# A change to a kernel

A Trainium2 kernel in raw Bass. Each change is traced through the code before it is run; then its result is given, and at the end why.

## The inputs

From the reference program:

~~~python
kernel_name = 'mk_gnn_preln_d4_gnn_r32_470e0b'
~~~

The reference program's inputs, by name, type and shape:

~~~text
x: float32 [3125, 128]
src: int32 [53125]
dst: int32 [53125]
edge_attr_2: float32 [53125, 2]
edge_weight: float32 [53125]
L0_gnn_mW1: float32 [258, 128]
L0_gnn_mb1: float32 [128]
L0_gnn_mW2: float32 [128, 128]
L0_gnn_mb2: float32 [128]
L0_gnn_uW1: float32 [256, 128]
L0_gnn_ub1: float32 [128]
L0_gnn_uW2: float32 [128, 128]
L0_gnn_ub2: float32 [128]
L0_gnn_gamma: float32 [128]
L0_gnn_beta: float32 [128]
L1_gnn_W1: float32 [128, 128]
L1_gnn_b1: float32 [128]
L1_gnn_W2: float32 [128, 128]
L1_gnn_b2: float32 [128]
L2_gnn_W: float32 [128, 128]
L2_gnn_bias: float32 [128]
~~~

## The kernel

This version passes the check below. Parts that the changes do not touch are left out, as marked.

~~~python
import concourse.bass as bass
from concourse import mybir
from contextlib import ExitStack
def gnn_kernel(nc, x_in, src_in, dst_in, ea_in, ew_in, mW1, mb1, mW2, mb2, uW1, ub1, uW2, ub2,
               gamma, beta, W1, b1, W2, b2, W3, b3, out):
    fp32, bf16 = mybir.dt.float32, mybir.dt.bfloat16
    i32, u32, u8 = mybir.dt.int32, mybir.dt.uint32, mybir.dt.uint8
    fp32r = mybir.dt.float32r
    ALU = mybir.AluOpType
    ACT = mybir.ActivationFunctionType
    AX = mybir.AxisListType
    N, D = x_in.shape
# ... lines 13 to 15 left out
    NT = -(-N // 128)
    NP = NT * 128
    NR = N - (NT - 1) * 128
    NC = -(-NT // 4)
    TILES = [list(range(4 * j, min(4 * j + 4, NT))) for j in range(NC)]
    PARTS = 3
    QE = 512
    NQ = -(-E // QE)
    HALO = QE + 112
    QR = E - (NQ - 1) * QE
    QA = NQ // 16 * 16
    PAD_DST = 3135
    WIN = 125
    assert N <= PAD_DST < NP and NQ == 104 and QA == 96
# ... lines 30 to 63 left out
    win_tab = nc.dram_tensor("edge_windows", [ROWS16, 256], i32).ap()
# ... lines 65 to 72 left out
    with ctx:
        def sb(name, shape, dt=fp32):
            return ctx.enter_context(nc.sbuf_tensor(name, shape, dt))
        def sem(name):
            return ctx.enter_context(nc.semaphore(name))
# ... lines 78 to 93 left out
        rs = sb("rs", [128, NT])
        nb = sb("nb", [128, NT])
# ... lines 96 to 117 left out
        w_m1 = sb("w_m1", [128, 2, D])
# ... lines 119 to 197 left out
        pw_i = early[0:NQ, QE:QE + 2 * HALO].bitcast(i32)
        AT = QE + 2 * HALO
        ea_l = early[0:NQ, AT:AT + 2 * QE]
        ea_r = early[0:NQ, AT + 2 * QE:AT + 4 * QE].rearrange("p (i e) -> p i e", i=2)
        dst_b = early[0:NQ, AT + 4 * QE:AT + 4 * QE + QE // 2].bitcast(bf16)
        assert AT + 5 * QE <= 2 * NW * (KCOLS * (1 + PARTS) + 128) + 3 * 32 * NT
        Pst = G
        WE = GROUPS * 128
        win = pair[:, 0:2 * WE].rearrange("p (g e f) -> p g e f", g=GROUPS, f=2)
        win_i = pair[:, 0:2 * WE].bitcast(i32).rearrange("p (g e f) -> p g e f", g=GROUPS, f=2)
        def temp(n):
            return pair[:, (2 + n) * WE:(3 + n) * WE]
        def by_block(a):
            return a.rearrange("p (g e) -> p g e", g=GROUPS)
        Dd, T_a, T_b, T_c, T_d = (temp(n) for n in range(5))
        less = by_block(T_d)[:, :, 0:32]
        NCH = 4 * NQ
        wat = [0]
        def again(words):
            wat[0] += words
            return room[:, wat[0] - words:wat[0]]
        z_iota = again(NP)
        z_oh = again(NP)
        z_G = again(2 * D).rearrange("p (k d) -> p k d", k=2)
        z_R = again(D)
        z_dsti = again(NCH).bitcast(i32)
        z_dstf = again(NCH)
        z_w = again(NCH)
        z_ea = again(2 * NCH).rearrange("p (c i) -> p c i", i=2)
        z_ix = again(2).bitcast(u32)
        z_wc = again(2 * D).rearrange("p (i d) -> p i d", i=2)
        z_mb = again(D)
        z_st = again(2 * 4 * D).rearrange("p (k c) -> p k c", k=2)
        assert wat[0] <= RING * UC * 16 * NT
        ps = ctx.enter_context(nc.psum_tensor("ps", [128, 8 * 512], fp32))
        def bank(j, n=512):
            return ps[:, 512 * j:512 * j + n]
        def block_out(hh):
            return ps[:, 1024 * (2 + hh):1024 * (3 + hh)].rearrange("p (b c) -> p b c", b=NW)
        def q_bank(n):
            at = 256 if 2 <= n < LEAD else 128
            return bank(2 + n % 2)[:, at:at + 128]
        def dense_bank(j):
            return j if j else 7
        def P_row(j):
# ... lines 243 to 248 stand in the diff
        s_ea = sem("ea_loaded")
        s_xc = [sem(f"x_loaded_{k}") for k in range(3)]
        s_wt = sem("weights_loaded")
        s_q125 = sem("window_tail_loaded")
        s_dve = sem("dve_chain")
        s_act = sem("act_chain")
        s_pool = sem("pool_chain")
        s_lst = sem("first_counts_loaded")
        s_prev = sem("dst_before_quad_loaded")
        s_of = sem("quad_of_block")
        s_lg = sem("last_dst_in_psum")
        s_pk = sem("edges_packed")
        s_pst = sem("edge_windows_stored")
        s_sidx = sem("windows_known")
        s_win = sem("windows_gathered")
        s_dr = sem("dst_in_window")
        s_drs = sem("dst_row_stored")
        s_eap = sem("ea_split")
        s_eas = sem("ea_rows_stored")
        s_srcf = sem("src_as_float")
        s_edT = sem("edges_transposed")
        s_edE = sem("edges_by_column")
        s_unp = sem("windows_unpacked")
        s_kmm = sem("keys_transposed")
        s_kev = sem("keys_read")
        s_wp = sem("weight_parts")
        s_whole = sem("edges_counted")
        s_fmm = sem("flag_summed")
        s_flag = sem("flag_known")
        s_zero = sem("sums_zeroed")
        s_deg = sem("degrees_by_block")
        s_dst4 = sem("degrees_stored")
        s_dld = sem("degrees_loaded")
        s_degT = sem("degrees_by_node")
        s_rb = sem("bias_of_sums")
        s_dv = sem("degree_factors")
        s_x0 = sem("h0_and_x_biased")
        LN = range(5)
        s_var = [sem(f"ln{n}_variance") for n in LN]
        s_root = [sem(f"ln{n}_root") for n in LN]
        s_norm = [sem(f"ln{n}_scale") for n in LN]
        s_rows = [sem(f"ln{n}_rows") for n in LN]
        STAGES = ["T0", "P", "Q", "A", "U", "V", "T1", "O1", "T2", "O2", "O3"]
        mm = {n: sem(f"{n}_done") for n in STAGES}
        ev = {n: sem(f"{n}_read") for n in STAGES}
        s_pt = sem("p_rows_stored")
# ... lines 295 to 341 left out
        def width(j):
            return 128 * len(TILES[j])
        def tiles_of(a, j):
            return a[:, TILES[j][0]:TILES[j][-1] + 1, :]
# ... lines 346 to 376 left out
            at = of.index((s, m)) + 1
            return WIDE_SEM[by], (CON if by == "POOL" else 0) + at
        def all_multiplied(s, j):
            return max(place[s][NG * j + i] for i in range(NG)) + 1
        def widen(eng, s, m, copy):
            j, i, n = m // NG, m % NG, place[s][m]
            c = chunk_steps(j)[1]
            if s == 1 and j == 0:
                eng.wait_ge(s_lst, 16)
            else:
                eng.wait_ge(*landed(s, j, 0))
            if n >= 4:
                eng.wait_ge(s_den[s], n - 3)
            of = count_bufs[AT_C[s][j]][:, 0:c, GT * i:GT * i + GT, :].rearrange("p u h c -> p h u c")
            to = wide[n % 4][:, :, 0:32 * c].rearrange("p h (u c) -> p h u c", c=32)
            return copy(to, of)
        def chunk_steps(j):
            return UC * j, min(UC, STEPS - UC * j)
        LOADS = [(1, j, 0) for j in range(1, NC)]
        LOADS += [(2, j, half) for j in range(NC) for half in range(2)][:2 * NC - 1]
        LOADS += [(3, j, 0) for j in range(NC)]
        def landed(*load):
            n = LOADS.index(load)
            return s_ld[n % RING], 32 * (NPC // RING) + 16 * (n // RING + 1)
        NLOADS = 3 + 3 * (-(-(E // 128) // 64)) + 3
        def windows_of(a):
            return bass.AP(a.tensor, a.offset, [list(a.ap[0]), [32, 32], [1, 256]])
        def x_of(j):
            return (s_xc[0], 16) if j == 0 else (s_xc[1], 32) if j < 3 else (s_xc[2], 16 * (NC - 3))
        def load_degrees(eng, r):
            if r == 0:
                eng.wait_ge(s_dst4, 64)
            else:
                eng.dma_start(invb, deg_tab[2:3, 0:NP].to_broadcast([128, NP])).then_inc(s_dld, 16)
                eng.dma_start(aggT, deg_tab[3:4, 0:NP].to_broadcast([128, NP])).then_inc(s_dld, 16)
            for k in range(2):
                eng.dma_start(deg_r[:, k, :], deg_tab[k, 0:NP].rearrange("(t p) -> t p", p=128)).then_inc(s_dld, 16)
        def inv_of(g):
            at = PW * (g % 3) if g < IN_SWEEP else 0
            return inv_p[:, at:at + 128 * len(PIECES[g])]
        def cnt_of(g):
            at = PW * (g % 3) if g < IN_SWEEP else 0
            return cnt_p[:, at:at + 128 * len(PIECES[g])]
        @block.sync
        def _(sp):
# ... lines 422 to 431 stand in the diff
            flat = ea_in.rearrange("e i -> (e i)")
            sp.dma_start(ea_l[0:QA, :], flat[0:QA * 2 * QE].rearrange("(p e) -> p e", e=2 * QE)).then_inc(s_ea, 16)
            sp.wait_ge(s_pad, 7)
            sp.dma_start(ea_l[QA:NQ - 1, :],
# ... lines 436 to 445 stand in the diff
                sp.dma_start(Qr[WIN:WIN + 1, k, :], mb1.rearrange("(a d) -> a d", a=1)).then_inc(s_q125, 16)
            sp.wait_ge(s_dr, 2)
            sp.dma_start(dst_row, dst_b).then_inc(s_drs, 16)
            sp.wait_ge(s_eap, 1)
            sp.dma_start(ea_rows.rearrange("i (q e) -> q i e", e=QE), ea_r).then_inc(s_eas, 16)
            def rows_of_two(q):
                k = q // 2 % (TS // 2)
                sp.dma_start(row_bc[:, 2 * k:2 * k + 2, :],
                             bass.AP(dst_row.tensor, q * QE, [[0, 128], [QE, 2], [1, QE]])).then_inc(s_row[k], 16)
                sp.dma_start(sT[WIN + 1:128, 2 * k:2 * k + 2, :],
                             ea_rows[:, q * QE:(q + 2) * QE].rearrange("i (k e) -> i k e", k=2)).then_inc(s_ear[k], 16)
            def piece_degrees(g):
                n, k = 128 * len(PIECES[g]), g % 3
                at = cols_at(PIECES[g])
                if g >= 3:
                    sp.wait_ge(ev["A"], g - 2 if g < IN_SWEEP else IN_SWEEP)
                sp.dma_start(inv_of(g), deg_tab[2:3, at].to_broadcast([128, n])).then_inc(s_ld[k], 16)
                sp.dma_start(cnt_of(g), deg_tab[0:1, at]).then_inc(s_ld[k], 16)
            sp.wait_ge(s_drs, 16)
# ... lines 465 to 470 stand in the diff
                     (cols[:, 1:2], ub1.rearrange("(p a) -> p a", a=1))]
            for slot, v in ((B_U2, ub2), (B_GA, gamma), (B_BE, beta), (B_L1, b1), (B_L1B, b2), (B_L2, b3)):
                loads.append((bc[:, slot, :], v.rearrange("(a d) -> a d", a=1).to_broadcast([128, D])))
            assert len(loads) == NWT - 2
            for q in range(NQ):
                if 0 <= q - 8 < len(loads):
                    to, of = loads[q - 8]
                    sp.dma_start(to, of).then_inc(s_wt, 16)
                if q % 2 == 1 and q + TS < NQ:
                    sp.wait_ge(s_pre, q + 1)
                    sp.wait_ge(s_sT, q + 1)
                    rows_of_two(q - 1 + TS)
                if q == 49:
                    sp.wait_ge(s_deg, 4)
                    for k in range(4):
                        sp.dma_start(deg_tab[k, :].rearrange("(g p w) -> p g w", g=GROUPS, w=4), degw[:, k, :, :])\
                            .then_inc(s_dst4, 16)
                if q == 30:
                    for k in range(OUTS // 2):
                        sp.wait_ge(s_cst[k], 16 * (UC // OUTS))
                    sp.dma_start(first_c[:, :, :, :].rearrange("p u h c -> p u (h c)"),
                                 cnt_tab[0:UC, :, :].rearrange("u p c -> p u c")).then_inc(s_lst, 16)
                if q == 52:
                    load_degrees(sp, 0)
                    for g in range(3):
                        piece_degrees(g)
                if q > BEGIN and (q - BEGIN) % APART == 2 and 3 <= (q - BEGIN) // APART + 3 < IN_SWEEP:
                    piece_degrees((q - BEGIN) // APART + 3)
                if q == BEGIN + APART * IN_SWEEP - 1:
                    piece_degrees(IN_SWEEP)
                u = q - LAG
                if u >= 0 and u % 2 == 1:
                    k = u // 2 % (OUTS // 2)
                    sp.wait_ge(s_cev, 2 * (u + 1))
                    sp.dma_start(cnt_tab[u - 1:u + 1, :, :].rearrange("u p c -> p u c"),
                                 cnt_out[:, 2 * k:2 * k + 2, :, :].rearrange("p u h c -> p u (h c)")).then_inc(s_cst[k], 16)
                    sp.wait_ge(s_wev, 2 * (u + 1))
                    sp.dma_start(w_tab[u - 1:u + 1, :, :].rearrange("u p c -> p u c"),
                                 w_out[:, 2 * k:2 * k + 2, :, :].rearrange("p u h c -> p u (h c)")).then_inc(s_wst[k], 16)
            def wait_widened(s, j):
                for i in range(NG):
                    sp.wait_ge(*widened(s, NG * j + i))
            def load_counts(s, j):
                u0, c = chunk_steps(j)
                sp.dma_start(count_bufs[AT_C[s][j]][:, 0:c, :, :].rearrange("p u h c -> p u (h c)"),
# ... lines 516 to 556 left out
            def store_out(r):
                for j, tiles in enumerate(TILES):
# ... lines 559 to 571 left out
            with sp.Else():
# ... lines 573 to 576 left out
                for i in range(2):
                    sp.dma_start(z_wc[:, i, :], mW1[2 * D + i:2 * D + i + 1, :].to_broadcast([128, D])).then_inc(z_ld, 16)
# ... lines 579 to 584 left out
                                     allow_slow_non_contiguous=True)\
                            .then_inc(z_ld, 16)
                    sp.dma_start(z_ea[:, c0:c1, :], ea_in[128 * c0:128 * c1, :].rearrange("(c p) i -> p c i", p=128))\
                        .then_inc(z_ld, 16)
                some = E - 128 * whole_c
                for to, of in ((z_dsti, dst_in), (z_w, ew_in)):
                    sp.dma_start(to[0:some, whole_c:whole_c + 1], of[128 * whole_c:E].rearrange("(p c) -> p c", c=1))\
                        .then_inc(z_ld, 16)
                sp.dma_start(z_ea[0:some, whole_c, :], ea_in[128 * whole_c:E, :]).then_inc(z_ld, 16)
                for j in range(NC):
                    c = 4 if j < NC - 1 else NT - 4 * (NC - 1)
                    sp.wait_ge(ev["Q"], j + 1)
                    sp.dma_start(Q_tab[512 * j:512 * j + 128 * c, :].rearrange("(t p) d -> p t d", p=128),
                                 z_st[:, j % 2, 0:128 * c].rearrange("p (t d) -> p t d", d=D)).then_inc(z_qst, 16)
                sp.wait_ge(z_deg, 2)
                sp.dma_start(deg_tab[0:1, 0:NP], ST[0:1, :]).then_inc(s_dst4, 16)
                sp.dma_start(deg_tab[1:2, 0:NP], ST[1:2, :]).then_inc(s_dst4, 16)
                sp.dma_start(deg_tab[2:3, 0:NP], invb[0:1, :]).then_inc(s_dst4, 16)
                sp.dma_start(deg_tab[3:4, 0:NP], aggT[0:1, :]).then_inc(s_dst4, 16)
                sp.wait_ge(s_dst4, 128)
                load_degrees(sp, 1)
                for s, tile, ready in ((2, h, s_rows[2]), (3, h, s_rows[3]), (4, g3, s_rows[4])):
                    sp.wait_ge(ready, seen(s, 1, NC - 1))
                    sp.dma_start(row_tabs[s].rearrange("(t p) d -> p t d", p=128), tile[:, :, :])\
                        .then_inc(z_kst, 16)
                store_out(1)
        @block.gpsimd
        def _(pool):
            links = [0]
            def link(ins):
                links[0] += 1
                ins.then_inc(s_pool, 1)
                pool.wait_ge(s_pool, links[0])
            def count_up(to, pattern, base=0, step=0):
                return pool.iota(to, pattern=pattern, base=base, channel_multiplier=step,
                                 allow_small_or_imprecise_dtypes=True)
            count_up(pio[:, :], [[0, 1]], step=1).then_inc(s_con, 1)
            count_up(pio_i[:, :], [[0, 1]], step=1).then_inc(s_con, 1)
            pool.memset(eps[:, :], EPS).then_inc(s_con, 1)
            link(pool.memset(ident[:, :], 0.0))
            pool.affine_select(out=ident[:, :], in_=ident[:, :], compare_op=ALU.not_equal, fill=1.0, base=0,
                               pattern=[[-1, 128]], channel_multiplier=1).then_inc(s_con, 1)
            count_up(thr[:, :], [[512, GROUPS]], step=4).then_inc(s_con, 1)
            count_up(iota[:, :], [[1, 128]]).then_inc(s_con, 1)
            pool.memset(onesr[:, :], 1.0).then_inc(s_con, 1)
# ... lines 630 to 636 stand in the diff
            for j in range(2):
                normed_rows(j)
            pool.wait_ge(s_w, 48)
# ... lines 640 to 651 stand in the diff
            pool.wait_ge(s_pt, 16 * NC)
            for q in range(NQ):
                if q >= GS:
                    pool.wait_ge(s_pre, q - GS + 1)
                for c in range(4):
                    rows_at(G[:, q % GS, c, :], P_tab, idx[:, q, c:c + 1]).then_inc(s_gat[q % GS], 16)
                if q == 2:
                    pool.wait_ge(s_pst, 32)
                    pool.wait_ge(s_sidx, 1)
                    for g in range(GROUPS):
                        rows_at(win_i[:, g, :, :].rearrange("p e f -> p (e f)"), win_tab, sidx[:, g:g + 1])\
                            .then_inc(s_win, 16)
            def widen_group(s, m):
                widen(pool, s, m, pool.tensor_copy).then_inc(s_con, 1)
            def lo_part(j):
                pool.wait_ge(s_hi, NPC + j + 1)
                pool.tensor_tensor(tiles_of(Hr[:, :, 1, :], j), tiles_of(g3, j), tiles_of(hi_read, j), ALU.subtract)\
                    .then_inc(s_lo, 1)
            pool.wait_ge(s_oh, NQ)
            pool.wait_ge(s_bop, STEPS)
            widen_group(1, 0)
            pool.wait_ge(s_pre, NQ)
            widen_group(1, 1)
            widen_group(1, 2)
            for k in range(OUTS // 2):
                pool.wait_ge(s_cst[k], stored_blocks())
            for m in (3, 5, 6, 7, 4):
                widen_group(1, m)
            for m in range(8, GROUPS_1):
                if widener(1, m) == "POOL":
                    widen_group(1, m)
            for j in range(4):
                lo_part(j)
            pool.wait_ge(s_den[1], GROUPS_1)
            widen_group(3, 0)
            pool.wait_ge(s_den[2], 2 * NC - 3)
            widen_group(3, 1)
            pool.wait_ge(s_den[2], 2 * NC - 2)
            widen_group(3, 2)
            widen_group(3, 3)
            lo_part(4)
            for m in range(4, GROUPS_1):
                if widener(3, m) == "POOL":
                    widen_group(3, m)
            pool.wait_ge(s_flag, 1)
# ... lines 697 to 699 left out
            with pool.Else():
# ... lines 701 to 704 left out
                for s in (1, 2, 3, 4):
                    if s == 1:
                        pool.wait_ge(z_qst, 16 * NC)
                        pool.wait_ge(s_pt, 32 * NC)
# ... lines 709 to 720 left out
        def _(act):
# ... lines 722 to 729 left out
            for tile, array, arrived in edges_in:
                act.dma_start(tile[0:QA, 0:HALO], bass.AP(array.tensor, 0, [[QE, QA], [1, HALO]])).then_inc(arrived, 16)
            for n, (tile, array, arrived) in enumerate(edges_in):
                act.wait_ge(s_pad, n + 1)
                act.dma_start(tile[QA:NQ - 1, 0:HALO], bass.AP(array.tensor, QA * QE, [[QE, NQ - 1 - QA], [1, HALO]]))\
# ... lines 735 to 737 left out
            def root(n, r, parts=TILES):
# ... lines 739 to 743 left out
            def rows(n, r, to, func, source=None, parts=TILES):
                def stage(j):
                    act.wait_ge(s_norm[n], seen(n, r, j))
                    for k, t in enumerate(parts[j]):
                        of = bank(j)[:, 128 * k:128 * k + 128] if source is None else source[:, t, :]
                        last = act.activation(to[:, t, :], of, func, scale=rs[:, t:t + 1], bias=nb[:, t:t + 1])
# ... lines 750 to 759 left out
            def store_P_again(j):
                act.wait_ge(s_pt, 16 * (NC + j))
# ... lines 762 to 765 left out
                act.dma_start(P_tab[512 * j:512 * j + width(j), :].rearrange("(t p) d -> p t d", p=128),
                              to.rearrange("p (t d) -> p t d", d=D)).then_inc(s_pt, 16)
            root(0, 0)(0)
            root(0, 0)(1)
            def store_P(j):
                act.wait_ge(ev["P"], j + 1)
                act.dma_start(P_tab[512 * j:512 * j + width(j), :].rearrange("(t p) d -> p t d", p=128),
                              P_row(j)[:, 0:width(j)].rearrange("p (t d) -> p t d", d=D)).then_inc(s_pt, 16)
# ... lines 774 to 906 left out
            def late_part(r, j):
                for t in TILES[j]:
                    act.activation(h[:, t, :], x[:, t, :], ACT.Relu, scale=rs[:, t:t + 1], bias=nb[:, t:t + 1])
                act.wait_ge(mm["O2"], r * NC + j + 1)
                for t in TILES[j]:
# ... lines 912 to 914 left out
            def scaled_rows(r):
                def stage(j):
                    act.wait_ge(s_norm[4], r * NC + j + 1)
                    for t in TILES[j]:
# ... lines 919 to 969 left out
                pipeline((0, root(4, 1)), (1, scaled_rows(1)))
                for j in range(NC):
                    late_part(1, j)
                again_sums(4)
        @block.vector
        def _(dve):
            links = [0]
            def link(ins):
                links[0] += 1
                ins.then_inc(s_dve, 1)
                dve.wait_ge(s_dve, links[0])
            dve.memset(src_l[QA:NQ, :], 0).then_inc(s_pad, 1)
            dve.memset(dst_l[QA:NQ, :], PAD_DST).then_inc(s_pad, 1)
            dve.memset(w_l[QA:NQ, :], 0.0).then_inc(s_pad, 1)
            dve.memset(prev_i[0:1, :], -1).then_inc(s_pad, 1)
            dve.memset(x[:, NT - 1, :], 0.0).then_inc(s_pad, 1)
            def variance(n, r, source=None, parts=TILES):
                def stage(j):
                    for k, t in enumerate(parts[j]):
                        of = bank(j)[:, 128 * k:128 * k + 128] if source is None else source[:, t, :]
                        last = dve.bn_stats(bn[:, t, :], of)
                    link(last)
                    for t in parts[j]:
                        last = dve.bn_aggr(mv[:, t, :], bn[:, t, :])
                    last.then_inc(s_var[n], 1)
                return stage
            def norm(n, r, by=None, more=(), parts=TILES):
                def stage(j):
                    ts = tiles_at(parts[j])
                    dve.wait_ge(s_root[n], seen(n, r, j))
                    link(dve.reciprocal(rs[:, ts], sd[:, ts]))
                    if by is not None:
                        link(dve.tensor_tensor(rs[:, ts], rs[:, ts], dv[:, by, ts], ALU.mult))
                    last = dve.scalar_tensor_tensor(nb[:, ts], mv[:, ts, 0], -1.0, rs[:, ts], ALU.mult, ALU.mult)
                    if more:
                        link(last)
                    for factor, scale, bias in more:
                        dve.tensor_tensor(scale[:, ts], rs[:, ts], dv[:, factor, ts], ALU.mult)
                        last = dve.tensor_tensor(bias[:, ts], nb[:, ts], dv[:, factor, ts], ALU.mult)
                    last.then_inc(s_norm[n], 1)
                return stage
            dve.memset(sT[96:128, :, :], 1.0).then_inc(s_pad, 1)
            dve.memset(ea_l[QA:NQ, :], 0.0).then_inc(s_pad, 1)
            dve.wait_ge(s_con, 2)
            link(dve.tensor_single_scalar(q8_i[:, :], pio_i[:, :], 3, ALU.arith_shift_right))
# ... lines 1015 to 1023 stand in the diff
            dve.tensor_copy(src_f, src_l).then_inc(s_srcf, 1)
            dve.wait_ge(s_dst, 48)
            link(dve.tensor_copy(dst_f, dst_l))
            dve.wait_ge(s_srcf, 1)
# ... lines 1028 to 1038 stand in the diff
            dve.tensor_copy(prev_f[0:NQ, :], prev_i[0:NQ, 1:2])
            dve.tensor_copy(last16[0:NQ, 0:32], dst_f[:, 15:QE:16])
            dve.wait_ge(s_con, 9)
            dve.tensor_scalar(last16[0:NQ, 32:33], pio[0:NQ, :], 32.0, None, ALU.mult)
            link(dve.tensor_scalar(T_a[0:NQ, :], T_c[0:NQ, :], dst_f[:, QE - 1:QE], None, ALU.is_gt))
            dve.scalar_tensor_tensor(T_b[0:NQ, :], T_c[0:NQ, :], prev_f[0:NQ, 0:1], T_a[0:NQ, :], ALU.is_gt, ALU.subtract)\
                .then_inc(s_of, 1)
            for n, (b, to) in enumerate(((2, idx), (1, dstT))):
                dve.wait_ge(s_edT, n + 1)
                dve.tensor_copy(to[:, :, :].rearrange("p q c -> p c q"),
                                bank(b, 4 * NQ).rearrange("p (c q) -> p c q", c=4)).then_inc(s_edE, 1)
            dve.tensor_reduce(span[0:NQ, 0:1], dst_f[:, 0:QE], AX.X, ALU.min)
            link(dve.tensor_reduce(span[0:NQ, 1:2], dst_f[:, 0:QE], AX.X, ALU.max))
            dve.tensor_tensor(span[0:NQ, 2:3], span[0:NQ, 0:1], sq[0:NQ, :], ALU.is_lt)
            link(dve.tensor_tensor(span[0:NQ, 3:4], span[0:NQ, 1:2], sq[0:NQ, :], ALU.subtract))
            link(dve.tensor_scalar(span[0:NQ, 3:4], span[0:NQ, 3:4], float(WIN - 1), None, ALU.is_gt))
            dve.wait_ge(s_con, 8)
            dve.tensor_tensor(whole[0:NQ, 1:2], span[0:NQ, 2:3], span[0:NQ, 3:4], ALU.add)
            dve.wait_ge(s_pk, 2)
            dve.memset(ST[:, :], 0.0).then_inc(s_zero, 1)
            def windows_begin():
                dve.wait_ge(s_lg, 1)
                found = bank(0, 33 * GROUPS).rearrange("p (g e) -> p g e", e=33)
                link(dve.tensor_tensor(less, found[:, :, 0:32],
                                       thr[:, :].rearrange("p (g a) -> p g a", a=1).to_broadcast([128, GROUPS, 32]),
                                       ALU.is_lt))
                link(dve.tensor_reduce(c16[:, :], less, AX.X, ALU.add))
                link(dve.tensor_tensor(c16[:, :], c16[:, :], found[:, :, 32], ALU.add))
                link(dve.tensor_scalar(c16[:, :], c16[:, :], float(ROWS16 - 1), None, ALU.min))
                dve.tensor_copy(sidx[:, :], c16[:, :]).then_inc(s_sidx, 1)
            def add(q):
                if q in SLOT:
                    name, g = SLOT[q]
                    dve.wait_ge(mm[name], g + 1)
                elif q + LEAD < NQ:
                    dve.wait_ge(s_Qmm, q + LEAD + 1)
                else:
                    dve.wait_ge(s_seg, q + 1)
                if q == 0:
                    dve.wait_ge(s_zero, 1)
                else:
                    dve.wait_ge(s_add, q)
                at = first(q)
                dve.tensor_tensor(ST[:, at:at + 128], ST[:, at:at + 128], bank(2 + q % 2, 128), ALU.add)\
                    .then_inc(s_add, 1)
# ... lines 1084 to 1097 left out
            def block_operands(u):
# ... lines 1099 to 1107 left out
                for a in range(PARTS):
                    last = dve.tensor_tensor(mov[:, k, 1 + a, :, :, :], mov[:, k, 0, :, :, :],
                                             blocks_of(Wp[:, a, :], u, KCOLS), ALU.mult)
                last.then_inc(s_bop, 1)
            def unpack():
# ... lines 1113 to 1121 left out
                link(dve.scalar_tensor_tensor(T_a, Dd, 0.0, T_a, ALU.is_ge, ALU.mult))
                dve.tensor_reduce(whole[:, 0:1], T_a, AX.X, ALU.add).then_inc(s_whole, 1)
                dve.tensor_single_scalar(by_block(T_c.bitcast(i32)), pk, 127, ALU.bitwise_and)
                link(dve.scalar_tensor_tensor(T_b, T_b.bitcast(i32), 4.0, Dd, ALU.mult, ALU.add))
                dve.scalar_tensor_tensor(T_b, T_b, float(KBASE), T_a, ALU.add, ALU.mult).then_inc(s_unp, 1)
# ... lines 1127 to 1135 left out
            def find_flag():
# ... lines 1137 to 1140 left out
                dve.tensor_tensor(flag_i[:, :], whole1[:, 2:3], whole1[:, 3:4], ALU.mult).then_inc(s_flag, 1)
            def block_degrees(w):
                dve.wait_ge(s_kmm, 3)
                link(dve.tensor_scalar(T_b, Dd, float(w), None, ALU.is_equal))
                dve.tensor_reduce(degw[:, 0, :, w], by_block(T_b), AX.X, ALU.add)
                link(dve.tensor_tensor(by_block(T_c), by_block(T_b), win[:, :, :, 1], ALU.mult))
                last = dve.tensor_reduce(degw[:, 1, :, w], by_block(T_c), AX.X, ALU.add)
# ... lines 1148 to 1155 left out
            def bias_h0(r):
                dve.wait_ge(s_wt, 16 * NWT)
                dve.wait_ge(mm["T0"], (r + 1) * NC)
                dve.scalar_tensor_tensor(h[:, :, :], h[:, :, :], 0.0, bias_of(B_U2, NT), ALU.max, ALU.add).then_inc(s_x0, 1)
            def bias_x(*slots):
                for slot in slots:
                    link(dve.tensor_tensor(x[:, :, :], x[:, :, :], bias_of(slot, NT), ALU.add))
# ... lines 1163 to 1165 left out
            def read_A_piece(g, of):
# ... lines 1167 to 1170 left out
                dve.tensor_tensor(agg_of(g), of, inv_of(g), ALU.mult).then_inc(ev["A"], 1)
# ... lines 1172 to 1174 left out
            def residual_piece(g):
                ts = tiles_at(PIECES[g])
                dve.wait_ge(s_rows[1], g + 1)
                link(dve.tensor_tensor(h[:, ts, :], h[:, ts, :], bias_of(B_GA, len(PIECES[g])), ALU.mult))
                link(dve.tensor_tensor(x[:, ts, :], x[:, ts, :], h[:, ts, :], ALU.add))
# ... lines 1180 to 1199 left out
            for q in range(NQ + 1):
                if q >= 1:
                    add(q - 1)
# ... lines 1203 to 1221 left out
                if q == 50:
                    bias_x(B_BE)
                    link(dve.tensor_tensor(bc[:, B_L1, :], bc[:, B_L1, :], bc[:, B_L1B, :], ALU.add))
# ... lines 1225 to 1227 left out
            def factors_begin(r):
                dve.wait_ge(s_degT, r + 1)
                link(dve.tensor_copy(deg[:, :, :], bank(3 if r == 0 else 7, 2 * NT).rearrange("p (k t) -> p k t", k=2)))
                dve.tensor_scalar(dv[:, T1_, :], deg[:, 0, :], 1.0, None, ALU.add)
                link(dve.tensor_scalar(dv[:, SELF3, :], deg[:, 1, :], 1.0, None, ALU.add))
                dve.tensor_scalar(dv[:, DINV2, :], dv[:, SELF3, :], 0.0, None, ALU.is_gt)
                dve.tensor_scalar(dv[:, T0_, :], dv[:, SELF3, :], TINY, None, ALU.max).then_inc(s_dv, 1)
            def factors_end(r):
# ... lines 1236 to 1238 left out
                dve.tensor_tensor(dv[:, DINV2, :], dv[:, DINV2, :], dv[:, T0_, :], ALU.mult)
                link(dve.tensor_scalar(dv[:, D09, :], dv[:, DINV3, :], 0.9, None, ALU.mult))
                link(dve.tensor_tensor(dv[:, SELF3, :], dv[:, D09, :], dv[:, DINV3, :], ALU.mult))
                dve.tensor_scalar(dv[:, SELF3, :], dv[:, SELF3, :], 0.1, None, ALU.add).then_inc(s_dv, 1)
                dve.wait_ge(s_dv, 3 * r + 3)
            def scale_sums(j):
                dve.wait_ge(z_acc, NC + j + 1)
                dve.tensor_tensor(part_of(ST, j), part_of(ST, j), part_of(invb, j), ALU.mult).then_inc(s_sc, 1)
            def read_A(j):
# ... lines 1248 to 1250 left out
                dve.tensor_tensor(part_of(aggT, j), part_of(aggT, j), bank(j, width(j)), ALU.add).then_inc(ev["A"], 1)
# ... lines 1252 to 1254 left out
            def residual(j):
                n = len(TILES[j])
                dve.wait_ge(s_rows[1], seen(1, 1, j))
                link(dve.tensor_tensor(tiles_of(h, j), tiles_of(h, j), bias_of(B_GA, n), ALU.mult))
                link(dve.tensor_tensor(tiles_of(x, j), tiles_of(x, j), tiles_of(h, j), ALU.add))
# ... lines 1260 to 1292 left out
            def add_O1(r):
                def stage(j):
                    dve.wait_ge(mm["O1"], r * NC + j + 1)
                    dve.tensor_tensor(tiles_of(x, j), tiles_of(x, j), bank_of(j), ALU.add).then_inc(ev["O1"], 1)
# ... lines 1297 to 1305 left out
            def add_sums(j):
# ... lines 1307 to 1309 left out
                dve.tensor_tensor(part_of(ST, j), bank(dense_bank(j), width(j)), part_of(hT, j), ALU.add)\
                    .then_inc(s_acc[2], 1)
            def add_O2(r):
                def stage(j):
                    dve.wait_ge(mm["O2"], r * NC + j + 1)
                    for k, t in enumerate(TILES[j]):
                        last = dve.scalar_tensor_tensor(x[:, t, :], bank(j)[:, 128 * k:128 * k + 128],
                                                        dv[:, DINV2, t:t + 1], x[:, t, :], ALU.mult, ALU.add)
# ... lines 1318 to 1324 left out
            def late_part(r, j):
                dve.wait_ge(s_bias, r * NC + j + 1)
                link(dve.tensor_tensor(tiles_of(x, j), tiles_of(x, j), tiles_of(h, j), ALU.add))
# ... lines 1328 to 1332 left out
            def finish(r, j):
                late_part(r, j)
                dve.wait_ge(mm["O3"], r * NC + j + 1)
                for k, t in enumerate(TILES[j]):
                    last = dve.scalar_tensor_tensor(own[:, t, :], bank(j)[:, 128 * k:128 * k + 128],
                                                    dv[:, D09, t:t + 1], own[:, t, :], ALU.mult, ALU.add)
                link(last)
                dve.scalar_tensor_tensor(tiles_of(h, j), tiles_of(own, j), 0.0, tiles_of(x, j), ALU.max, ALU.add)\
# ... lines 1341 to 1360 left out
            with dve.Else():
# ... lines 1362 to 1383 left out
                with dve.Fori(0, NCH) as c:
                    onehot_all(1, c)
                    dve.wait_ge(z_gat[1], c * 32 + 32)
                    dve.scalar_tensor_tensor(z_R, z_wc[:, 0, :], z_ea[:, bass.ds(c, 1), 0], z_G[:, 0, :],
                                             ALU.mult, ALU.add).then_inc(z_step, 1)
                    dve.wait_ge(z_step, c * 4 + 1)
                    dve.scalar_tensor_tensor(z_R, z_wc[:, 1, :], z_ea[:, bass.ds(c, 1), 1], z_R, ALU.mult, ALU.add).then_inc(z_step, 1)
                    dve.wait_ge(z_step, c * 4 + 2)
                    dve.tensor_tensor(z_R, z_R, z_G[:, 1, :], ALU.add).then_inc(z_step, 1)
                    dve.wait_ge(z_step, c * 4 + 3)
                    dve.tensor_tensor(z_R, z_R, z_mb, ALU.add).then_inc(z_step, 1)
                    dve.wait_ge(z_step, c * 4 + 4)
                    dve.tensor_scalar(z_R, z_R, 0.0, None, ALU.max).then_inc(z_rdy, 1)
                bias_h0(1)
                bias_x(B_BE)
                layer0(1)
                with dve.Fori(0, NCH) as c:
                    onehot_all(2, c)
                    dve.wait_ge(z_gat[2], c * 16 + 16)
                    dve.tensor_copy(z_R, z_G[:, 0, :]).then_inc(z_rdy, 1)
                layer1(1)
                with dve.Fori(0, NCH) as c:
                    onehot_all(3, c)
                    dve.wait_ge(z_gat[3], c * 16 + 16)
                    dve.tensor_scalar(z_R, z_G[:, 0, :], z_w[:, bass.ds(c, 1)], None, ALU.mult).then_inc(z_rdy, 1)
                layer2(1)
                with dve.Fori(0, NCH) as c:
                    onehot_all(4, c)
                    dve.wait_ge(z_gat[4], c * 16 + 16)
                    dve.tensor_copy(z_R, z_G[:, 0, :]).then_inc(z_rdy, 1)
                layer3(1)
        @block.tensor
        def _(pe):
            def transposes(to, source, tiles):
                for n, t in enumerate(tiles):
                    last = pe.transpose(ps[:, to + 128 * n:to + 128 * n + 128], source[:, t, :], ident[:, :])
                return last
            def last_dst():
                pe.wait_ge(s_of, 1)
                for g in range(GROUPS):
                    last = pe.matmul(bank(0)[:, 33 * g:33 * g + 33], T_b[0:NQ, 128 * g:128 * g + 128], last16[0:NQ, :],
                                     start=True, stop=True)
                last.then_inc(s_lg, 1)
            def edges(n, array, ready):
                pe.wait_ge(ready, 1)
                for c in range(4):
                    last = pe.transpose(ps[:, 512 * n + NQ * c:512 * n + NQ * (c + 1)],
                                        array[:, 128 * c:128 * c + 128], ident[0:NQ, 0:NQ])
                last.then_inc(s_edT, 1)
# ... lines 1433 to 1438 stand in the diff
                return stage
            def node_rows(stage_name, r, weights):
                def stage(j):
                    pe.wait_ge(ev["T0"], r * NC + j + 1)
                    if j >= 2:
                        pe.wait_ge(ev[stage_name], r * NC + j - 1)
                    for k, t in enumerate(TILES[j]):
                        last = pe.matmul(bank(6 + j % 2)[:, 128 * k:128 * k + 128], hT[:, 128 * t:128 * t + 128],
                                         weights, start=True, stop=True)
# ... lines 1448 to 1457 stand in the diff
                    edges(2, src_f, s_srcf)
                    edges(1, dst_r, s_dr)
            make_P(NC - 1)
            last_dst()
            def q_window(n):
                at = first(n)
                pe.matmul(q_bank(n), hT[:, at:at + 128], w_m1[:, 1, :], start=True, stop=True).then_inc(s_Qmm, 1)
            def pre(n):
                if n == 0:
                    pe.wait_ge(s_q125, 32 * QS + 16)
                pe.wait_ge(s_gat[n % GS], 64 * (n // GS + 1))
                pe.wait_ge(s_ear[n // 2 % (TS // 2)], 16 * (n // TS + 1))
                pe.wait_ge(s_sT, n + 1)
                pe.wait_ge(s_Qr, n + 1)
                if n >= 2:
                    pe.wait_ge(s_R, n - 1)
                for c in range(4):
                    to = bank(n % 2)[:, 128 * c:128 * c + 128]
                    pe.matmul(to, ident[:, :], G[:, n % GS, c, :], start=True, stop=False)
                    last = pe.matmul(to, sT[:, n % TS, 128 * c:128 * c + 128], Qr[:, n % QS, :], start=False, stop=True)
                last.then_inc(s_pre, 1)
            def seg(n):
                pe.wait_ge(s_R, n + 1)
                pe.wait_ge(s_oh, n + 1)
                if n >= 2:
                    pe.wait_ge(s_add, n - 1)
                pe.wait_ge(s_Qr, min(max(n - 1, 0) + LEAD, NQ))
                if n - 2 in SLOT:
                    name, g = SLOT[n - 2]
                    pe.wait_ge(ev[name], g + 1)
                for c in range(4):
                    last = pe.matmul(bank(2 + n % 2, 128), R[:, n % RS, c, :], oh[:, n % OS, c, :],
                                     start=c == 0, stop=c == 3)
                last.then_inc(s_seg, 1)
            def blocks(u, hh):
                if hh == 0:
                    pe.wait_ge(s_bop, u + 1)
                    if u == 0:
                        pe.wait_ge(s_kev, 3)
                        pe.wait_ge(s_flag, 1)
                if u >= 1:
                    pe.wait_ge(s_cev, 2 * u + hh - 1)
                    pe.wait_ge(s_wev, 2 * u + hh - 1)
                k = u % SETS
                for b in range(NW):
# ... lines 1503 to 1537 left out
            for q in range(NQ):
# ... lines 1539 to 1551 left out
                if q == 40:
                    pe.wait_ge(s_wt, 16 * NWT)
# ... lines 1554 to 1571 left out
            def make_V(j):
                pe.wait_ge(ev["U"], seen("U", 1, j))
                pe.wait_ge(s_x0, 2)
                for k, t in enumerate(TILES[j]):
# ... lines 1576 to 1579 left out
            def make_T(stage_name, r, *ready):
                def stage(j):
                    for s, count in ready:
                        pe.wait_ge(s, count(j))
                    transposes(512 * j, h, TILES[j]).then_inc(mm[stage_name], 1)
                return stage
            def make_T1(j):
                pe.wait_ge(s_lo, piece_of(TILES[j][-1]) + 1)
                if j >= 5:
                    pe.wait_ge(ev["T1"], j - 4)
                transposes(512 * T1_bank(j), h, TILES[j]).then_inc(mm["T1"], 1)
# ... lines 1591 to 1599 left out
            def by_node(stage_name, j, *products):
                for k, t in enumerate(TILES[j]):
# ... lines 1602 to 1643 left out
            def out3(have, base=0):
                def stage(j):
                    pe.wait_ge(have, base + j + 1)
                    transposes(512 * j, sums, TILES[j]).then_inc(mm["O3"], 1)
# ... lines 1648 to 1693 left out
            with pe.Else():
                pe.wait_ge(s_out, 16 * NC)
                pipeline((0, make_T0(1)), (1, node_rows("P", 1, w_m1[:, 0, :])))
                def make_Q(j):
                    pe.wait_ge(ev["P"], 2 * NC)
                    node_rows("Q", 0, w_m1[:, 1, :])(j)
# ... lines 1700 to 1746 left out
~~~

## The check

Each version is built for the chip and then run in the instruction-level simulator with its race detector on. The run must end, and the outputs must be finite and agree with the reference within bounds. A version can fail by a data race, a semaphore race, a deadlock, NaN or inf, wrong values, a read of memory that it has not written, or a refusal by the build. The simulator fills memory that was never written with NaN and refuses most reads of bytes that still belong to an earlier tile.

## Change 1, to the kernel above

~~~diff
--- before.py
+++ after.py
@@ -243,6 +243,7 @@
             return (Pst[:, j, :, :] if j < GS else R[:, 0, :, :]).rearrange("p t d -> p (t d)")
         s_con = sem("constants_made_then_counts_widened_by_pool")
         s_pad = sem("padding_made")
+        s_rows_v = sem("rows_by_vector")
         s_dst = sem("dst_loaded")
         s_src = sem("src_loaded")
         s_w = sem("weights_of_edges_loaded")
@@ -422,10 +423,10 @@
             for j in range(NC - 1):
                 sp.dma_start(x[:, 4 * j:4 * j + 4, :],
                              x_in[512 * j:512 * j + 512, :].rearrange("(t p) d -> p t d", p=128)).then_inc(x_of(j)[0], 16)
+                if j in (1, 2):
+                    sp.dma_start(w_m1[:, j - 1, :], mW1[(j - 1) * D:j * D, :]).then_inc(s_wt, 16)
             sp.wait_ge(s_pad, 5)
             sp.dma_start(x[0:NR, NT - 1, :], x_in[128 * (NT - 1):N, :]).then_inc(x_of(NC - 1)[0], 16)
-            for k in range(2):
-                sp.dma_start(w_m1[:, k, :], mW1[k * D:k * D + D, :]).then_inc(s_wt, 16)
             for q0, q1 in ((1, QA + 1), (QA + 1, NQ)):
                 sp.dma_start(prev_i[q0:q1, :], bass.AP(dst_in.tensor, q0 * QE - 2, [[QE, q1 - q0], [1, 2]]))\
                     .then_inc(s_prev, 16)
@@ -436,10 +437,6 @@
                          flat[QA * 2 * QE:(NQ - 1) * 2 * QE].rearrange("(p e) -> p e", e=2 * QE)).then_inc(s_ea, 16)
             sp.dma_start(ea_l[NQ - 1:NQ, 0:2 * QR],
                          flat[(NQ - 1) * 2 * QE:2 * E].rearrange("(a e) -> a e", a=1)).then_inc(s_ea, 16)
-            sp.wait_ge(s_pk, 2)
-            for q0, q1 in ((0, QA), (QA, NQ)):
-                sp.dma_start(win_tab[32 * q0:32 * q1, :].rearrange("(q j) c -> q j c", j=32), windows_of(pw_i[q0:q1, :]))\
-                    .then_inc(s_pst, 16)
             sp.dma_start(mb2r[:, :], mb2.rearrange("(a p) -> a p", a=1)).then_inc(s_q125, 16)
             for k in range(QS):
                 sp.dma_start(Qr[WIN + 1:128, k, :], mW1[2 * D:2 * D + 2, :]).then_inc(s_q125, 16)
@@ -465,6 +462,11 @@
             sp.wait_ge(s_eas, 16)
             for q in range(0, TS, 2):
                 rows_of_two(q)
+            sp.wait_ge(s_pk, 2)
+            sp.wait_ge(s_pt, 16 * (NC - 1))
+            for q0, q1 in ((0, QA), (QA, NQ)):
+                sp.dma_start(win_tab[32 * q0:32 * q1, :].rearrange("(q j) c -> q j c", j=32), windows_of(pw_i[q0:q1, :]))\
+                    .then_inc(s_pst, 16)
             loads = [(w_m2[:, :], mW2), (w_u1[:, 0, :], uW1[0:D, :]), (w_u1[:, 1, :], uW1[D:2 * D, :]),
                      (w_u2[:, :], uW2), (w_11[:, :], W1), (w_12[:, :], W2), (w_3[:, :], W3),
                      (cols[:, 0:1], mb2.rearrange("(p a) -> p a", a=1)),
@@ -630,7 +632,7 @@
             pool.memset(whole[:, :], 0.0).then_inc(s_con, 1)
             def normed_rows(j):
                 pool.wait_ge(s_norm[0], j + 1)
-                for t in TILES[j]:
+                for t in TILES[j][0:2]:
                     last = pool.tensor_scalar(h[:, t, :], x[:, t, :], rs[:, t:t + 1], nb[:, t:t + 1], ALU.mult, ALU.add)
                 last.then_inc(s_rows[0], 1)
             count_up(T_c, [[4, NBLK]]).then_inc(s_con, 1)
@@ -640,12 +642,12 @@
             pool.tensor_copy(pw[:, :, 1], w_l).then_inc(s_pk, 1)
             for j in range(2, NC):
                 normed_rows(j)
+            pool.wait_ge(s_ea, 48)
+            pool.tensor_copy(ea_r, ea_l.rearrange("p (e i) -> p i e", i=2)).then_inc(s_eap, 1)
             count_up(npio[:, :], [[0, 1]], step=-1).then_inc(s_con, 1)
             count_up(iota_k[:, :, :], [[1, KCOLS], [0, 2]], base=KBASE).then_inc(s_con, 1)
             count_up(iota_l[:, :, :], [[1, 128], [0, 2]]).then_inc(s_con, 1)
             pool.memset(zerob[:, :], 0.0).then_inc(s_con, 1)
-            pool.wait_ge(s_ea, 48)
-            pool.tensor_copy(ea_r, ea_l.rearrange("p (e i) -> p i e", i=2)).then_inc(s_eap, 1)
             def rows_at(to, table, at):
                 return pool.indirect_dma_start(to, None, table, bass.IndirectOffsetOnAxis(ap=at, axis=0))
             pool.wait_ge(s_edE, 1)
@@ -1015,9 +1017,15 @@
             link(dve.tensor_copy(sq[:, :], q8_i[:, :]))
             link(dve.scalar_tensor_tensor(sq[:, :], pio[:, :], 30.0, sq[:, :], ALU.mult, ALU.add))
             link(dve.tensor_scalar(sq[:, :], sq[:, :], -47.0, 0.0, ALU.add, ALU.max))
+            def normed_rows(j):
+                dve.wait_ge(s_norm[0], j + 1)
+                for t in TILES[j][2:4]:
+                    last = dve.tensor_scalar(h[:, t, :], x[:, t, :], rs[:, t:t + 1], nb[:, t:t + 1], ALU.mult, ALU.add)
+                last.then_inc(s_rows_v, 1)
             dve.wait_ge(*x_of(0))
             variance(0, 0, x)(0)
             norm(0, 0)(0)
+            normed_rows(0)
             dve.wait_ge(*x_of(1))
             variance(0, 0, x)(1)
             dve.wait_ge(s_src, 48)
@@ -1028,11 +1036,13 @@
             dve.scalar_tensor_tensor(pw_i.rearrange("p (e f) -> p e f", f=2)[:, :, 0], dst_f, 4096.0, src_f,
                                      ALU.mult, ALU.add).then_inc(s_pk, 1)
             norm(0, 0)(1)
+            normed_rows(1)
             for j in range(2, NC):
                 dve.wait_ge(*x_of(j))
                 variance(0, 0, x)(j)
                 if j > 2:
                     norm(0, 0)(j - 1)
+                    normed_rows(j - 1)
             norm(0, 0)(NC - 1)
             dve.tensor_scalar(dst_r, dst_f[:, 0:QE], sq[0:NQ, 0:1], None, ALU.subtract).then_inc(s_dr, 1)
             dve.wait_ge(s_prev, 32)
@@ -1433,6 +1443,8 @@
             def make_T0(r):
                 def stage(j):
                     pe.wait_ge(s_rows[0], r * NC + j + 1)
+                    if r == 0 and len(TILES[j]) > 2:
+                        pe.wait_ge(s_rows_v, j + 1)
                     if j >= 2:
                         pe.wait_ge(ev["T0"], r * NC + j - 1)
                     transposes(512 * (4 + j % 2), h, TILES[j]).then_inc(mm["T0"], 1)
@@ -1448,10 +1460,11 @@
                     last.then_inc(mm[stage_name], 1)
                 return stage
             pe.wait_ge(s_con, 4)
-            pe.wait_ge(s_wt, 32)
             make_P = node_rows("P", 0, w_m1[:, 0, :])
             for j in range(NC):
                 make_T0(0)(j)
+                if j == 1:
+                    pe.wait_ge(s_wt, 32)
                 if j:
                     make_P(j - 1)
                 if j == NC - 2:
~~~

### Trace

1. Hunks in order.
 - New semaphore `s_rows_v`.
 - SP: the two `w_m1` loads move in between the `x` loads (`s_wt`).
 - SP: the `win_tab` stores (`s_pst`, reading `pw_i`) leave their early place.
 - SP: they return after `rows_of_two`, now behind `s_pk` and a new wait on `s_pt`.
 - Pool: `normed_rows` writes only `TILES[j][0:2]` of `h`.
 - Pool: the `ea_r` copy (`s_eap`) moves ahead of four constant writes on `s_con`.
 - DVE: a new `normed_rows` writes `TILES[j][2:4]` of `h`, counting `s_rows_v`. It is called for chunks 0, 1 and `j - 1` in the loop.
 - PE: `make_T0` waits on `s_rows_v`, and the `s_wt` wait moves to `j == 1`.

2. Sizes. `assert N <= PAD_DST < NP` with PAD_DST 3135 gives NP = 3200, since N ≤ 3135 means at most 25 tiles and NP > 3135 means at least 25. So NT = 25 and NC = ceil(25/4) = 7. TILES[0..5] hold four tiles each and TILES[6] = [24].

3. Does every tile of `h` get written?
 - Pool runs j = 0..6: tiles 4j and 4j+1, and tile 24 for j = 6, so `last` is always bound.
 - DVE makes direct calls for 0 and 1. The loop j = 2..6 with `if j > 2` calls 2, 3, 4, 5. That makes six calls, each with two tiles.
 - Chunk 6 has no slice [2:4] and is not called, so no unbound `last` occurs there.
 All 25 tiles are covered, each by one engine.

4. PE side. For j = 0..5 `len(TILES[j]) > 2`, so PE waits `s_rows_v` at 1..6, and DVE gives six. For j = 6 the wait is skipped and `s_rows[0] >= 7` covers tile 24. Both halves are complete before `transposes(..., h, TILES[j])`.

5. Does the DVE read its own `rs` and `nb` stale? The Trainium skill, on the Vector engine, warns that a same-engine read after write needs a semaphore. In `norm`, the reciprocal into `rs` goes through `link`, and the `nb` write carries `last.then_inc(s_norm[n], 1)`. The new function opens with `dve.wait_ge(s_norm[0], j + 1)`. The j-th norm gives exactly that count, and only the DVE raises it in this phase. `x` was awaited by `x_of(j)` before the variance. The operands are SBUF tensors with [128,1] scalars, a legal form.

6. Later overwrites of `h` and `x`. `bias_h0` waits `mm["T0"] >= 7`, which follows both row semaphores through PE. It rewrites `h` in place only after the transposes. The DVE's new reads of `x` precede its own later `bias_x`, and the `mm["T0"]` wait in `bias_h0` covers them through `s_rows_v`.

7. `w_m1`. Loads are issued at j = 1 and j = 2 of `range(6)`, so two increments of 16. PE now waits 32 at j == 1, just before `make_P(0)`, the first reader. Can later `s_wt` loads fill that 32? They start at q = 8 in SP's loop. At q = 1 SP waits `s_pre >= 2`, which PE reaches only after its `s_wt` wait. The 32 therefore means exactly these two loads.

8. The `ea_r` move on Pool. `s_ea >= 48` needs three SP loads, the last two behind `s_pad >= 7`. The DVE's seven memsets come before its first wait on `s_con`, so no cycle exists. `s_con` keeps its order: the ninth increment (`T_c`) still comes before this point, so the DVE's `s_con, 9` is met. The region starting at AT + 1024 is clear of `pw_i`, which ends at 512 + 1248 = 1760 = AT.

9. The `win_tab` stores. Their first reader, the window gather on Pool at q == 2, waits `s_pst >= 32`, both stores. `pw_i` is now read later. Visible overwriters of that area, such as the block operands, come after windows are gathered and unpacked; the exact aliasing lies in left-out lines.

10. Can the new wait deadlock? `sp.wait_ge(s_pt, 16 * (NC - 1))` is 96. ACT's `store_P(j)` follows `ev["P"]`, which follows PE's `make_P`. PE's chunk loop needs `s_rows`, `s_rows_v`, `s_wt`, `s_srcf` and `s_dr`, fed by DVE, Pool and earlier SP loads, and `ev["T0"]` and `ev["P"]`, fed by ACT. None of them needs `s_pst` or a later SP instruction. SP passes.

11. What can meet 96? `store_P` is called per chunk, each `.then_inc(s_pt, 16)`, seven stores making 112, as Pool's `pool.wait_ge(s_pt, 16 * NC)` confirms. The wait wants 96 while the seventh store may be out. Is store 6 held back until SP has passed? Its condition is `act.wait_ge(ev["P"], j + 1)`, i.e. 7, after `make_P(NC - 1)`. PE reaches that without SP's help, and no line printed makes ACT wait on SP there. So stores 5 and 6 can be in flight together.

12. Does queue order save it? The Trainium skill, on DMA, says a DMA's 16 increments come from engines that finish independently, that completion is not FIFO per issuing engine, and that two DMAs in flight on one semaphore let a later one's increments fill an earlier one's count. Store 6's early increments can fill store 5's count: 96 is then met with store 5 outstanding. The wait can be met by different sets of increments.

13. Does it hurt data? SP's following stores read `pw_i` and write `win_tab`, neither of which is P data. `s_pk >= 2` covers the packing, so no byte depends on the 96 and values would stay right. It is a semaphore race without a data race.

14. Does the earlier code avoid such waits? The `x` loads use separate semaphores with full totals: `(s_xc[1], 32)` for both chunks 1 and 2, and `16 * (NC - 3)` for chunks 3 to 6. Gathers into `G` use one semaphore per slot, and rows one per pair of slots. `store_P_again(j)` waits `16 * (NC + j)`, everything issued so far. The new 96 is the only printed wait on a strict subset of increments that may be in flight together.

15. Weighing. The row split, weight wait and `ea_r` move all close. The remaining fault is the partial count on `s_pt`, possible whenever ACT issues the seventh store before SP's wait is met. The forecast is that the race detector reports a semaphore race at that wait. The doubt is whether it treats stores of one queue as ordered.

Verdict before the run: it fails with a semaphore race (chance of passing: 27 in 100).

### Result

The version failed with a semaphore race.

~~~text
SemaphoreRace: SP (I-93) waits for semaphore $187 p_rows_stored >= 96, which can be met by Activation (I-2459) (incremented it to 16), Activation (I-2467) (incremented it to 32), Activation (I-2475) (incremented it to 48), Activation (I-2481) (incremented it to 64), Activation (I-2489) (incremented it to 80), Activation (I-2493) (incremented it to 96) and also by Activation (I-2467) (incremented it to 32), Activation (I-2475) (incremented it to 48), Activation (I-2481) (incremented it to 64), Activation (I-2489) (incremented it to 80), Activation (I-2493) (incremented it to 96), Activation (I-2497) (incremented it to 112): on hardware the wait may pass after either.
~~~

## Trying a fix

Steps 11 and 12 found it: SP (I-93) on `s_pt`, printed as `p_rows_stored >= 96`, counts six of seven stores, and Activation (I-2497), the increment to 112, can replace (I-2467)'s predecessor (I-2459). The wait must count all NC stores, as Pool's does.

~~~diff
--- before.py
+++ after.py
@@ -464,5 +464,5 @@
                 rows_of_two(q)
             sp.wait_ge(s_pk, 2)
-            sp.wait_ge(s_pt, 16 * (NC - 1))
+            sp.wait_ge(s_pt, 16 * NC)
             for q0, q1 in ((0, QA), (QA, NQ)):
                 sp.dma_start(win_tab[32 * q0:32 * q1, :].rearrange("(q j) c -> q j c", j=32), windows_of(pw_i[q0:q1, :]))\
~~~

A wait for 112 needs every `store_P` increment, and `store_P_again` raises `s_pt` only after waiting for at least that count, so its increments are ordered after those counted. The printed path to store 6 runs through PE, and needs no later SP line, so a deadlock is unlikely. The remaining risk is a fault hidden behind the first, such as `pw_i` being overwritten in left-out lines before the delayed stores have read it. Chance of passing: 85 in 100.

The patched version passed the check.

The pass confirms that the wait for 112 cures the race and that SP is not stalled; the patched version was not run on a chip. It gives up the overlap of the `win_tab` stores with the seventh P store. "The wait must count all NC stores" is too strong: a separate semaphore for that store would also make 96 unambiguous. The other hunks passed only together.

## Why change 1 failed

The deciding rule comes from the message, and the Trainium skill's DMA page supports it: where DMAs in flight share one semaphore, a count below their total does not say which have landed. Among increments of equal size, as here, an uncounted one is safe only when it is ordered after the wait or after the increments that the wait counted. The seventh store is ordered after neither.

Before the change the `win_tab` stores had no wait on `s_pt`, and the printed P reader, Pool, waited for the full `16 * NC`.

On a chip the early pass looks harmless: the stores that follow read `pw_i`, covered by `s_pk`, and write `win_tab`. No printed line uses the 96 to protect P data, and Pool's gathers wait for `16 * NC` themselves. Not run.

The trace in hindsight. Steps 11 and 12 decided it. Step 12's example has store 5 outstanding, and the message's second set leaves out the first store; both follow from the same rule. The patched version, which differs only in the wait on `s_pt`, passed the race detector with every other wait unchanged. Step 9 rested on left-out aliasing, and the pass showed no fault there. The result settles the doubt of step 15: the completions of stores from one issuing queue are not taken as ordered.

To carry over. When a wait names fewer than all the increments that its semaphore can get, check that each increment it does not count is ordered after the wait or after the increments it counts; one issuing queue does not order the completions of its DMAs.
